# A change to a kernel

A Trainium2 kernel in raw Bass. Each change is traced through the code before it is run; then its result is given, and at the end why.

## The inputs

From the reference program:

~~~python
kernel_name = 'mk_conv_seq_d2_conv_nchw96_2a3662'
~~~

The reference program's inputs, by name, type and shape:

~~~text
x: float32 [32, 96, 56, 56]
L0_conv_conv_w: float32 [96, 1, 7, 7]
L0_conv_conv_b: float32 [96]
L0_conv_ln_g: float32 [96]
L0_conv_ln_b: float32 [96]
L0_conv_w1: float32 [96, 384]
L0_conv_b1: float32 [384]
L0_conv_w2: float32 [384, 96]
L0_conv_b2: float32 [96]
L0_conv_layer_scale: float32 [96, 1, 1]
L1_conv_gamma: float32 [96]
L1_conv_beta: float32 [96]
L1_conv_alpha: float32 []
L1_conv_ln1_g: float32 [96]
L1_conv_ln1_b: float32 [96]
L1_conv_in_proj_w: float32 [96, 384]
L1_conv_conv_w: float32 [192, 1, 3, 3]
L1_conv_conv_b: float32 [192]
L1_conv_x_proj_w: float32 [4, 38, 192]
L1_conv_dt_w: float32 [4, 192, 6]
L1_conv_dt_b: float32 [4, 192]
L1_conv_A_logs: float32 [768, 16]
L1_conv_Ds: float32 [768]
L1_conv_outnorm_g: float32 [192]
L1_conv_outnorm_b: float32 [192]
L1_conv_out_proj_w: float32 [192, 96]
~~~

## The kernel

This version passes the check below. Parts that the changes do not touch are left out, as marked.

~~~python
from contextlib import ExitStack
import concourse.bass as bass
from concourse import mybir
F32 = mybir.dt.float32
F32R = mybir.dt.float32r
ALU = mybir.AluOpType
ACT = mybir.ActivationFunctionType
C = 96
H = W = 56
PIX = H * W
ROWS = 8
RT = ROWS * W
NR = H // ROWS
STEPS = 2 * NR
# ... lines 15 to 17 left out
HALF = TAPS // 2
# ... lines 19 to 22 left out
CS = 8
WPX = CS * CS
NWX = W // CS
WPI = (H // CS) * NWX
TW = 8
TOK = TW * WPX
DN = 2 * C
NS = 16
# ... lines 31 to 57 stand in the diff
    return ap.rearrange("p (w i j) -> p w i j", i=CS, j=CS)
def turned(ap):
    return ap.rearrange("p (w i j) -> p w j i", i=CS, j=CS)
def layer0(nc, x, conv_w, conv_b, ln_g, ln_b, w1, b1, w2, b2, layer_scale, gamma, beta, alpha, act_d, base_d):
    NB = x.shape[0]
    ctx = ExitStack()
    with ctx:
        def sb(name, shape, dt=F32):
            return ctx.enter_context(nc.sbuf_tensor(name, shape, dt))
        def ps(name, shape):
            return ctx.enter_context(nc.psum_tensor(name, shape, F32))
        def sem(name):
            return ctx.enter_context(nc.semaphore(name))
# ... lines 71 to 76 left out
        sq = sb("sq", [C, RT])
# ... lines 78 to 85 left out
        scale = sb("scale", [C, 2, 2])
# ... lines 87 to 106 left out
        consts = sem("consts")
# ... lines 108 to 136 left out
        with nc.Block() as block:
# ... lines 138 to 140 left out
                def load(b, par):
                    one = pixels[bass.ds(b, 1)].rearrange("a c f -> (a c) f")
                    for cb in range(3):
                        for s in range(PROWS):
                            top = (HALF - s) * W
                            sp.dma_start(shifted[32 * s:32 * s + 32, par, cb, top:top + PIX],
                                         one[32 * cb:32 * cb + 32, :]).then_inc(img_in[par], 16)
                    sp.dma_start(image[:, par, :], one).then_inc(img_in[par], 16)
# ... lines 149 to 324 left out
            def _(dve):
# ... lines 326 to 443 left out
                        body(i)
# ... lines 445 to 471 stand in the diff
    with ctx:
        def sb(name, shape, dt=F32):
            return ctx.enter_context(nc.sbuf_tensor(name, shape, dt))
        def ps(name, shape):
            return ctx.enter_context(nc.psum_tensor(name, shape, F32))
# ... lines 477 to 483 stand in the diff
        xp_l = sb("xp_l", [128, 2, NJ, 128])
# ... lines 485 to 487 left out
        mean_y = sb("mean_y", [128, 128])
# ... lines 489 to 497 left out
        skip_l = sb("skip_l", [JB, NJ, JB])
# ... lines 499 to 503 left out
        eps1 = sb("eps1", [128, 1])
# ... lines 505 to 516 stand in the diff
        sp_r = sb("sp_r", [128, TOK])
        sp_a = sb("sp_a", [128, TOK])
# ... lines 519 to 534 stand in the diff
        pp = ps("pp", [128, TOK])
        wl, consts, a_exp_done, a_built, wfold, wbias, wbiased = [
            sem(n + "_1") for n in "wl consts a_exp_done a_built wfold wbias wbiased".split()]
        pp_ready, pp_read = sem("pp_ready"), sem("pp_read")
        (act_in, ln_done, rs_done, shifts, u_done, z_done) = [
            sem(n + "_1") for n in "act_in ln_done rs_done shifts u_done z_done".split()]
        (sp_exp, sp_ln, sp_act, sp_prod, sp_min, dl_done, hd_done, reset_done) = [
# ... lines 542 to 556 stand in the diff
        def has(t):
            return 0 <= t < NT if isinstance(t, int) else True
        def uses_before(b, name):
            at = [n for n, _ in PP].index(name)
            ahead = sum(off == 1 for _, off in PP)
# ... lines 562 to 572 left out
        def tile_of(b, name):
            return b + dict(PP)[name]
        def turned_by(T, f, j):
# ... lines 576 to 585 stand in the diff
            due = []
            for first, f, j in CHAINS:
                T = b + 1 - f - (first + lag) // STEPS1
# ... lines 589 to 593 left out
        with nc.Block() as block:
            @block.sync
            def _(sp):
                loads = []
                def load(dst, src):
                    loads.append(sp.dma_start(dst, src).then_inc(wl, 16))
                sp.wait_ge(consts, 2)
                load(in_l, in_w)
                load(lng[:, 0:1], ln_g.rearrange("(c a) -> c a", a=1))
# ... lines 603 to 611 stand in the diff
                    load(dsk[:], Ds.rearrange("(k j c) -> c k j", c=JB, j=NJ))
                    for part, (rows, first) in enumerate(PARTS):
                        its = slice(first, first + rows)
# ... lines 615 to 618 left out
                    for f in range(2):
                        for h in range(2):
                            k = f + 2 * h
                            top = JB * h
# ... lines 623 to 660 left out
                def shift_rows(b):
                    sp.wait_ge(pp_read, uses_before(b, "xin1") + 1)
                    for dy in range(3):
                        a, c = max(0, 1 - dy), CS - max(0, dy - 1)
                        for r in range(3):
                            src = xi[32 * r:32 * r + 32, :, :].rearrange("p m (w x) -> p (m w) x", x=WPX)
                            dst = xs[32 * dy:32 * dy + 32, 2 * r:2 * r + 2, :].rearrange("p m (w x) -> p (m w) x", x=WPX)
                            sp.dma_start(dst[:, :, a * CS:c * CS],
                                         src[:, :, (a + dy - 1) * CS:(c + dy - 1) * CS]).then_inc(shifts, 16)
# ... lines 670 to 726 stand in the diff
                        else:
# ... lines 728 to 738 stand in the diff
                with sp.Fori(1, NT - 2, 1) as b:
# ... lines 740 to 745 left out
            def _(pool):
                def fill_diag(dst, base, pattern, fill=1.0):
                    return nc.gpsimd.affine_select(out=dst, in_=dst, compare_op=ALU.not_equal, fill=fill, base=base,
                                                   pattern=pattern, channel_multiplier=1)
# ... lines 750 to 758 left out
                fill_diag(ident[:], 0, [[-1, 128]]).then_inc(consts, 1)
                n += 2
                for h in range(2):
                    fill_diag(pick_b[:, NS * h:NS * h + NS], -(JB * h + ROW_B), [[-1, NS]]).then_inc(consts, 1)
                    n += 1
# ... lines 764 to 785 stand in the diff
                    nc.gpsimd.tensor_tensor(sp_y[:], sp_y[:], sp_w[:], ALU.mult).then_inc(sp_prod, 1)
# ... lines 787 to 794 left out
                def times_u(T, f, j):
# ... lines 796 to 803 left out
                    if f == 0:
                        nc.gpsimd.tensor_tensor(dd[:, 1, :], dd[:, 0, :], u[:, j, :], ALU.mult).then_inc(hd_done, 1)
                    else:
                        nc.gpsimd.tensor_tensor(windows(dd[:, 1, :]), windows(dd[:, 0, :]), turned(u[:, j, :]),
                                                ALU.mult).then_inc(hd_done, 1)
                def reset(T, f, j):
# ... lines 810 to 816 stand in the diff
                    pool.wait_ge(z_done, T + 1)
                    nc.gpsimd.tensor_tensor(yf[:], yf[:], z[:], ALU.mult).then_inc(g_done, 1)
# ... lines 819 to 837 left out
            def _(pe):
# ... lines 839 to 841 left out
                for m in range(2):
                    nc.tensor.matmul(pp[0:C, m:m + 1], in_l[:, C * m:C * m + C], lng[:, 1:2], start=True, stop=True)
                for part, (rows, first) in enumerate(PARTS):
                    last = nc.tensor.matmul(pp[0:rows, 2 + part:3 + part], in_l[:, DN + first:DN + first + rows],
# ... lines 846 to 893 stand in the diff
                    before = uses_before(b, name)
                    if not (isinstance(before, int) and before == 0):
                        pe.wait_ge(pp_read, before)
# ... lines 897 to 931 left out
                def steps_of(b, f, j):
                    free_bank(b, f"s{f}{j}")
                    nc.tensor.matmul(pp[:], dt_l[:, f, j, :], xd[:, f, :], start=True, stop=True).then_inc(pp_ready, 1)
# ... lines 935 to 951 stand in the diff
                    for part, (rows, _) in enumerate(PARTS):
                        last = nc.tensor.matmul(pp[:], mean_y[0:rows, :], yf[0:rows, part, :], start=part == 0, stop=part == 1)
                    last.then_inc(pp_ready, 1)
                def y_var(b):
# ... lines 956 to 962 stand in the diff
# ... lines 963 to 968 left out
                def front(b, p):
                    if has(b + 1):
# ... lines 971 to 978 left out
                        if p in S_XD:
                            x_dbl(b, S_XD.index(p))
# ... lines 981 to 994 stand in the diff
                        ahead, f, j = DUT[p]
                        if has(b + ahead):
                            inputs_turned(b, b + ahead, f, j)
                    if p in S_BT:
                        f = S_BT[p]
                        if has(b + 1 - f):
# ... lines 1001 to 1014 stand in the diff
# ... lines 1015 to 1019 left out
            def _(act):
# ... lines 1021 to 1025 left out
                nc.scalar.activation(xbias[:], pp[0:C, 0:2], ACT.Copy).then_inc(wbiased, 1)
                for part, (rows, _) in enumerate(PARTS):
                    nc.scalar.activation(zbias[0:rows, part:part + 1], pp[0:rows, 2 + part:3 + part],
                                         ACT.Copy).then_inc(wbiased, 1)
                act.wait_ge(wbiased, 3)
# ... lines 1031 to 1047 stand in the diff
                    nc.scalar.activation(sq[0:C, :], pp[0:C, :], ACT.Square).then_inc(pp_read, 1)
                def x_scale(b):
                    act.wait_ge(pp_ready, uses_before(b, "var") + 1)
                    nc.scalar.activation(sq[0:C, :], pp[0:C, :], ACT.Ln, bias=eps1[0:C, 0:1]).then_inc(ln_done, 1)
                    act.wait_ge(ln_done, b + 2)
                    nc.scalar.activation(pp[0:C, :], sq[0:C, :], ACT.Exp, scale=-0.5).then_inc(rs_done, 1)
                def x_in(b, m):
                    act.wait_ge(pp_ready, uses_before(b, f"xin{m}") + 1)
                    nc.scalar.activation(xi[0:C, m, :], pp[0:C, :], ACT.Identity, bias=xbias[:, m:m + 1]).then_inc(pp_read, 1)
                def conv_out(b, part):
                    act.wait_ge(pp_ready, uses_before(b, f"cv{part}") + 1)
# ... lines 1059 to 1065 stand in the diff
                        last = nc.scalar.activation(u[JB:128, j, :], rev(pp[rows, :], TOK), ACT.Identity,
                                                    bias=cbias[rows, part:part + 1])
                    last.then_inc(pp_read, 1)
# ... lines 1069 to 1076 left out
                def xd_out(b, f):
# ... lines 1078 to 1080 left out
                    for h in range(2):
                        rows = slice(JB * h, JB * h + JB)
                        src = rev(pp[rows, :], TOK) if h else pp[rows, :]
# ... lines 1084 to 1102 left out
                def logarithms(T, f, j):
# ... lines 1104 to 1108 left out
                    nc.scalar.activation(sp_w[:], sp_w[:], ACT.Exp, scale=-SP_P).then_inc(sp_act, 1)
                def inputs_turned(b, T, f, j):
# ... lines 1111 to 1136 stand in the diff
                    act.wait_ge(yln_done, b)
                    nc.scalar.activation(pp[:], sq[:], ACT.Exp, scale=-0.5).then_inc(yrs_done, 1)
                def y_affine(b, part):
                    rows, _ = PARTS[part]
                    act.wait_ge(pp_read, uses_before(b, "yvar") + 1)
                    nc.scalar.activation(yf[0:rows, part, :], yf[0:rows, part, :], ACT.Identity,
# ... lines 1143 to 1152 stand in the diff
                            logarithms(T, f, j)
                        if p in DUT:
# ... lines 1155 to 1167 stand in the diff
                                y_scale(b)
# ... lines 1169 to 1196 left out
            def _(dve):
                dve.wait_ge(wl, N_WLOADS * 16)
                dve.wait_ge(consts, N_CONSTS)
                nc.vector.tensor_scalar(in_g[:], in_l, lng[:, 0:1], None, ALU.mult)
                nc.vector.tensor_tensor(cw[:], eye3[:].unsqueeze(1).broadcast_to([C, 6 * NJ, 32]),
                                        cw_t[:].rearrange("p b x -> p (b x)").unsqueeze(2).broadcast_to([C, 6 * NJ, 32]),
# ... lines 1203 to 1227 stand in the diff
                    nc.vector.scalar_tensor_tensor(sp_y[:], sp_y[:], SP_LEAST, sp_a[:], ALU.max,
                                                   ALU.min).then_inc(sp_min, 1)
                def normalise(b):
                    dve.wait_ge(rs_done, b + 2)
# ... lines 1232 to 1242 left out
                def output(b):
                    dve.wait_ge(pp_ready, uses_before(b, "yout") + 1)
                    dve.wait_ge(base_in, b * 16)
                    nc.vector.scalar_tensor_tensor(res[:], pp[0:C, :], alp[:, 0:1], res[:], ALU.mult,
# ... lines 1247 to 1256 stand in the diff
                            if p == S_TAKEN:
# ... lines 1258 to 1275 left out
def program(nc, ap, out):
    NB = out.shape[0]
    act_d = nc.dram_tensor("act_d", (C, NB * PIX), F32, kind="Internal").ap()
    base_d = nc.dram_tensor("base_d", (C, NB * PIX), F32, kind="Internal").ap()
# ... lines 1280 to 1286 stand in the diff
    import concourse.bacc as bacc
    from concourse.bass_utils import run_bass_kernel_spmd
    nc = bacc.Bacc("TRN2", target_bir_lowering=False, num_devices=1)
    arrays, ap = {}, {}
    for name, value in inputs.items():
        a = np.ascontiguousarray(value)
        if a.ndim == 0:
# ... lines 1294 to 1299 left out
~~~

## The check

Each version is built for the chip and then run in the instruction-level simulator with its race detector on. The run must end, and the outputs must be finite and agree with the reference within bounds. A version can fail by a data race, a semaphore race, a deadlock, NaN or inf, wrong values, a read of memory that it has not written, or a refusal by the build. The simulator fills memory that was never written with NaN and refuses most reads of bytes that still belong to an earlier tile.

## Change 1, to the kernel above

~~~diff
--- before.py
+++ after.py
@@ -31,27 +31,29 @@
 RK = 6
 JB = 64
 NJ = DN // JB
-NQ = 2
-MQ = NS // NQ
-STEP = 1024
-SPU = TW * JB * MQ // STEP
-PHASE_J = [0, 0, 1, 2, 1, 2]
-PHASE_H = [0, 1, 0, 0, 1, 1]
-LAST_UNIT = [1, 4, 5]
+JC = 32
+NJC = DN // JC
+NG = 128 // JC
+MG = NS // NG
+WPS = TW // 2
+STEP = WPS * MG * WPX
+TQ = 32
+NE = WPX // TQ
+PHASE_J = [0, 1, 0, 1, 2, 3, 2, 3, 4, 5, 4, 5]
+PHASE_H = [0, 0, 1, 1] * 3
+LAST_STEP = [18, 22]
 UPP = len(PHASE_J)
-SPP = UPP * SPU
+SPP = 2 * UPP
 UNITS = 2 * UPP
 STEPS1 = 2 * SPP
-LAST_OF_H = [3, 5]
+INPUTS = 2 * NE * NG
 LNEPS = 1e-5
 ROOT_RESET = 2.0 ** 45
 A_LEAST = 1e-20
 SP_B, SP_P = 5 / 6, 0.6
 SP_SHIFT = 2.0 ** -21
 SP_LEAST = 2.0 ** -80
-NSLOT = 3
-TQ = 32
-CALLS = 8
+NSLOT = 6
 def rev(ap, n):
     return ap[:, n - 1::-1]
 def windows(ap):
@@ -445,27 +447,24 @@
                 body(NB // 2 - 1, last=True)
                 finish(NB // 2 - 1, 1)
 ROW_ONE, ROW_B, ROW_C = RK, 16, 32
-N_WLOADS = 4 + 2 + 3 + 1 + 4 * 2 + 2 * 2 * NJ * 5
-N_CONSTS = 33
+N_WLOADS = 4 + 4 + 3 + 1 + 4 * 2 + 2 * 2 * NJ * 5
+N_CONSTS = 31 + 128 // TQ
 PARTS = [(2 * JB, 0), (JB, 2 * JB)]
-PP = [("cen", 1), ("yf0", -1), ("s10", 0), ("var", 1), ("d02", 0), ("yf1", -1), ("ymean", -1), ("s11", 0), ("d10", 0),
+PP = [("cen", 1), ("var", 1), ("s10", 0), ("yf1", -1), ("d02", 0), ("ymean", -1), ("s11", 0), ("d10", 0),
       ("xin0", 1), ("xin1", 1), ("yvar", -1), ("s12", 0), ("d11", 0), ("cv0", 1), ("d12", 0), ("cv1", 1),
       ("xd0", 1), ("xd1", 1), ("s00", 1), ("z0", 1), ("z1", 1), ("yout", -1), ("s01", 1), ("d00", 1),
-      ("s02", 1), ("d01", 1)]
-S_CEN, S_VAR, S_NORM = 1, 5, 7
+      ("s02", 1), ("yf0", 0), ("d01", 1)]
+S_CEN, S_VAR, S_NORM = 1, 2, 4
 S_YF, S_YMEAN, S_TAKEN, S_YSQ, S_YVAR, S_SCALED, S_AFFINE, S_GATED, S_YOUT, S_OUT = (
-    [3, 8], 9, 11, 12, 15, 17, [19, 20], 21, 34, 36)
+    {46: (0, 0), 6: (-1, 1)}, 8, 10, 11, 15, 17, [19, 20], 21, 34, 36)
 S_XIN, S_CONV, S_SILU, S_XD, S_Z = [13, 14], [21, 26], 27, [28, 29], [32, 33]
 CHAINS = [(4, 1, 0), (11, 1, 1), (18, 1, 2), (31, 0, 0), (38, 0, 1), (45, 0, 2)]
 DUT = {12: (0, 1, 0), 20: (0, 1, 1), 25: (0, 1, 2), 40: (1, 0, 0), 47: (1, 0, 1), 7: (0, 0, 2)}
 L_LOG, L_PROD, L_MIN, L_U = 1, 2, 5, 5
 S_BT = {8: 1, 32: 0}
-BUILD = {0: (0, 1, 1), 2: (0, 1, 2), 4: (0, 1, 3),
-         12: (1, 0, 0), 14: (1, 0, 1), 17: (1, 0, 2), 18: (1, 0, 3), 21: (1, 1, 0),
-         24: (1, 1, 1), 26: (1, 1, 2), 28: (1, 1, 3),
-         36: (2, 0, 0), 38: (2, 0, 1), 41: (2, 0, 2), 42: (2, 0, 3), 45: (2, 1, 0)}
-S_YE = {14: (0, 0, 0), 26: (0, 0, 1), 30: (0, 0, 2), 38: (0, 1, 0), 2: (-1, 1, 1), 6: (-1, 1, 2)}
-LAG = 6
+BUILD = {18: (0, 0), 19: (0, 2), 20: (0, 1), 21: (0, 3), 22: (1, 0), 23: (1, 2), 24: (1, 1), 25: (1, 3)}
+S_YE = [10, 12, 18, 20, 26, 28]
+AHEAD, LAG = 4, 4
 def layer1(nc, ln_g, ln_b, in_w, conv_w, conv_b, xproj_w, dt_w, dt_b, A_logs, Ds, on_g, on_b, out_w, alpha,
            act_d, base_d, cd, out, NT):
     ctx = ExitStack()
@@ -477,7 +476,7 @@
         def sem(name):
             return ctx.enter_context(nc.semaphore(name))
         ident = sb("ident", [128, 128])
-        mask = sb("mask", [128, JB])
+        mask = sb("mask", [128, JC])
         mask_q = sb("mask_q", [128, TQ])
         pick_b = sb("pick_b", [128, 2 * NS])
         dt_l = sb("dt_l", [128, 2, NJ, 128])
@@ -505,12 +504,13 @@
         ones = sb("ones", [128, 1])
         resets = sb("resets", [128, TW])
         ones_up = sb("ones_up", [128, 1])
-        a_neg = sb("a_neg", [128, 4 * NJ, MQ])
+        a_neg = sb("a_neg", [128, 4 * NJC, MG])
         xa = sb("xa", [C, TOK])
         res = xa
         xc = sb("xc", [C, TOK])
         sq = sb("sq1", [128, TOK])
-        xi = sb("xi", [128, 2, TOK])
+        ye1 = sb("ye1", [128, 4, TOK])
+        xi = ye1[:, 0:2, :]
         xs = sb("xs", [C, 2 * NJ, TOK])
         u = sb("u", [128, NJ, TOK])
         xd = sb("xd", [128, 2, TOK])
@@ -519,16 +519,16 @@
         sp_y = sb("sp_y", [128, TOK])
         sp_w = sb("sp_w", [128, TOK])
         dd = sb("dd", [128, 2, TOK])
-        dl = sb("dl", [128, NJ, 2, TOK])
+        dl = sb("dl", [128, NJC, 2, TOK])
         du_t = sb("du_t", [128, NJ, TOK])
-        dg = sb("dg", [128, 2, SPU, NS * TQ])
-        cc = sb("cc", [128, 2, SPU, STEP])
-        state = sb("state", [128, NSLOT, TW, MQ * WPX])
-        ye0 = sb("ye0", [128, NJ, TOK])
+        dg = sb("dg", [128, 2, 4, NS * TQ])
+        cc = sb("cc", [128, 2, 2, STEP])
+        state = sb("state", [128, NSLOT, TW, MG * WPX])
+        ye0 = sb("ye0", [128, NJC, TOK])
         yf = sb("yf", [128, 2, TOK])
         zi = sb("zi", [128, 2, TOK])
         z = sb("z", [128, 2, TOK])
-        in_l = state[0:C, 0, 0, 0:4 * C]
+        in_l = state[0:C, 0, 0:2, :].rearrange("p w x -> p (w x)")[:, 0:4 * C]
         dbu = [ps(f"dbu{i}", [128, STEP]) for i in range(2)]
         yb = [ps(f"yb{i}", [128, TOK]) for i in range(2)]
         b_t = ps("b_t", [128, TOK])
@@ -542,15 +542,15 @@
             sem(n + "_1") for n in "sp_exp sp_ln sp_act sp_prod sp_min dl_done hd_done reset_done".split()]
         dl_in = [sem(f"dl_in{j}") for j in range(NJ)]
         cd_in = [sem(f"cd_in{f}") for f in range(2)]
-        cc_in = [[sem(f"cc_in{h}{s}") for s in range(SPU)] for h in range(2)]
+        cc_in = [[sem(f"cc_in{h}{s}") for s in range(2)] for h in range(2)]
         (bt_ready, dg_done, dbu_ready, da_done, scan_done, hc_done, ysum_done, ye_done) = [
             sem(n + "_1") for n in "bt_ready dg_done dbu_ready da_done scan_done hc_done ysum_done ye_done".split()]
         (ysq_done, yln_done, yrs_done, yaff_done, g_done, base_in, stored) = [
             sem(n + "_1") for n in "ysq_done yln_done yrs_done yaff_done g_done base_in stored".split()]
         SHIFTS = 9 * 16
-        DUPS = 4 * 16
-        CDS = 4 * 16
-        CCS = 2 * 16
+        DUPS = 4 * NG * 16
+        CDS = 4 * NG * 16
+        CCS = NG * 16
         STORES = TW * 16
         def later(t):
             return not (isinstance(t, int) and t == 0)
@@ -576,10 +576,14 @@
             name = f"d{f}{j}"
             return uses_before(T - dict(PP)[name], name)
         def unit(p):
-            f, of_phase = p // SPP, p % SPP // SPU
-            return f, PHASE_J[of_phase], PHASE_H[of_phase], p // SPU % NSLOT, p % SPU
-        def steps_before(T, f, of_phase):
-            return T * STEPS1 + f * SPP + of_phase * SPU
+            f, of_phase = p // SPP, p % SPP // 2
+            return f, PHASE_J[of_phase], PHASE_H[of_phase], p // 2 % NSLOT, p % 2
+        def block_of(ap, blk):
+            return ap[:, 128 * blk:128 * blk + 128]
+        def halves(ap):
+            return ap.rearrange("p (k x) -> p k x", k=2)
+        def by_place(ap):
+            return ap.rearrange("p (k q t) -> p q k t", k=2, t=WPX)
         def chain(T, f, j):
             return T * (2 * NJ) + f * NJ + j
         def chains_at(b, p, lag):
@@ -603,9 +607,9 @@
                 load(lng[:, 1:2], ln_b.rearrange("(c a) -> c a", a=1))
                 load(alp[:], alpha.partition_broadcast(C))
                 with nc.allow_non_contiguous_dma(reason="small weights, once"):
-                    for q in range(NQ):
-                        load(a_neg[JB * q:JB * q + JB, :, :],
-                             A_logs.rearrange("(g c) n -> c g n", c=JB)[:, :, MQ * q:MQ * q + MQ])
+                    for g in range(NG):
+                        load(a_neg[JC * g:JC * g + JC, :, :],
+                             A_logs.rearrange("(k c) n -> c k n", c=JC)[:, :, MG * g:MG * g + MG])
                     for dy in range(3):
                         load(cw_t[32 * dy:32 * dy + 32, :, :],
                              conv_w[:, 0, dy, :].rearrange("(b c) x -> c b x", c=32))
@@ -670,57 +674,54 @@
                 def both_halves(T, f, j):
                     sp.wait_ge(reset_done, chain(T, f, j) + 1)
                     for h in range(2):
-                        for q in range(NQ):
-                            sp.dma_start(dl[JB * q:JB * q + JB, j, h, :],
-                                         dd[JB * h:JB * h + JB, 0, :]).then_inc(dl_in[j], 16)
+                        for e in range(2):
+                            top = JB * h + JC * e
+                            for g in range(NG):
+                                sp.dma_start(dl[JC * g:JC * g + JC, 2 * j + e, h, :],
+                                             dd[top:top + JC, 0, :]).then_inc(dl_in[j], 16)
                 def c_out(b, f):
                     sp.wait_ge(pp_read, uses_before(b, f"xd{f}") + 1)
                     for h in range(2):
-                        for q in range(NQ):
-                            top = JB * h + ROW_C + MQ * q
-                            sp.dma_start(cd[f, h, q].rearrange("s v m t -> m (s v) t"),
-                                         xd[top:top + MQ, f, :].rearrange("m (w t) -> m w t", t=WPX)
-                                         ).then_inc(cd_in[f], 16)
+                        for g in range(NG):
+                            top = JB * h + ROW_C + MG * g
+                            for k in range(2):
+                                sp.dma_start(cd[f, h, g].rearrange("s (v k) m t -> k m (s v) t", k=2)[k],
+                                             halves(xd[top:top + MG, f, :])[:, k, :].rearrange("m (q t) -> m q t", t=WPX)
+                                             ).then_inc(cd_in[f], 16)
                 def c_rows(T, f, h, s):
                     phase = T * 2 + f
                     if h == 0 and s == 0:
                         sp.wait_ge(cd_in[f], T * CDS + CDS)
                     if later(phase):
-                        sp.wait_ge(hc_done, phase * SPP + (LAST_OF_H[h] * SPU + s + 1 - SPP))
-                    for q in range(NQ):
-                        sp.dma_start(cc[JB * q:JB * q + JB, h, s, :],
-                                     cd[f, h, q, s].rearrange("v m t -> (v m t)").partition_broadcast(JB)
+                        sp.wait_ge(hc_done, phase * SPP + (LAST_STEP[h] + s + 1 - SPP))
+                    for g in range(NG):
+                        sp.dma_start(cc[JC * g:JC * g + JC, h, s, :],
+                                     cd[f, h, g, s].rearrange("w m t -> (w m t)").partition_broadcast(JC)
                                      ).then_inc(cc_in[h][s], 16)
                 def body(b):
                     if has(b):
+                        c_rows(b, 0, 1, 0)
                         c_rows(b, 0, 1, 1)
                     if has(b - 1):
                         load_base(b)
                     if has(b):
-                        c_rows(b, 0, 1, 2)
-                        c_rows(b, 0, 1, 3)
                         both_halves(b, 0, 2)
                         both_halves(b, 1, 0)
-                        c_rows(b, 1, 0, 0)
                     if has(b + 1):
                         shift_rows(b)
                     if has(b):
-                        for s in range(1, SPU):
-                            c_rows(b, 1, 0, s)
                         both_halves(b, 1, 1)
+                        c_rows(b, 1, 0, 0)
+                        c_rows(b, 1, 0, 1)
                         c_rows(b, 1, 1, 0)
+                        both_halves(b, 1, 2)
                         c_rows(b, 1, 1, 1)
-                        both_halves(b, 1, 2)
-                        c_rows(b, 1, 1, 2)
-                        c_rows(b, 1, 1, 3)
                     if has(b + 1):
                         c_out(b, 0)
                     if has(b - 1):
                         store(b)
                     if has(b + 1):
                         both_halves(b + 1, 0, 0)
-                        c_rows(b + 1, 0, 0, 0)
-                        c_rows(b + 1, 0, 0, 1)
                     if has(b + 2):
                         if has(b - 1):
                             sp.wait_ge(stored, b * STORES)
@@ -728,11 +729,10 @@
                             sp.wait_ge(pp_ready, uses_before(b, "cen") + 1)
                         load_act(b + 2)
                     if has(b + 1):
-                        c_rows(b + 1, 0, 0, 2)
-                        c_rows(b + 1, 0, 0, 3)
+                        c_rows(b + 1, 0, 0, 0)
+                        both_halves(b + 1, 0, 1)
+                        c_rows(b + 1, 0, 0, 1)
                         c_out(b, 1)
-                        both_halves(b + 1, 0, 1)
-                        c_rows(b + 1, 0, 1, 0)
                 load_act(0)
                 body(-1)
                 body(0)
@@ -764,22 +764,24 @@
                 for i in range(4):
                     if i:
                         pool.wait_ge(consts, n)
-                    fill_diag(mask_q[:], -TQ * i, [[-1, TQ]]).then_inc(consts, 1)
+                    fill_diag(mask[:], -JC * i, [[-1, JC]]).then_inc(consts, 1)
                     n += 1
+                    if i < WPX * 2 // TQ:
+                        fill_diag(mask_q[:], -TQ * i, [[-1, TQ]]).then_inc(consts, 1)
+                        n += 1
                     if i < 3:
                         fill_diag(eye3[:], -32 * i, [[-1, 32]]).then_inc(consts, 1)
                         n += 1
                     if i < 2:
-                        fill_diag(mask[:], -JB * i, [[-1, JB]]).then_inc(consts, 1)
                         fill_diag(one_row[:], -(JB * i + ROW_ONE), [[0, 1]]).then_inc(consts, 1)
-                        n += 2
+                        n += 1
                 assert n == N_CONSTS
                 def times_c(b, p):
                     f, _, h, slot, s = unit(p)
                     pool.wait_ge(scan_done, b * STEPS1 + p + 1)
-                    if p % SPP < 2 * SPU:
+                    if p % SPP // 2 in (0, 2):
                         pool.wait_ge(cc_in[h][s], (b * 2 + f + 1) * CCS)
-                    its = state[:, slot, 2 * s:2 * s + 2, :].rearrange("p v x -> p (v x)")
+                    its = state[:, slot, WPS * s:WPS * s + WPS, :].rearrange("p w x -> p (w x)")
                     nc.gpsimd.tensor_tensor(its, its, cc[:, h, s, :], ALU.mult).then_inc(hc_done, 1)
                 def product(T, f, j):
                     pool.wait_ge(sp_act, chain(T, f, j) + 1)
@@ -810,7 +812,7 @@
                     phase = T * 2 + f
                     pool.wait_ge(hd_done, chain(T, f, j) + 1)
                     if later(phase):
-                        pool.wait_ge(da_done, phase * (UPP * MQ) + (LAST_UNIT[j] + 1 - UPP) * MQ)
+                        pool.wait_ge(da_done, phase * (UPP * MG) + (4 * j + 4 - UPP) * MG)
                     nc.gpsimd.tensor_tensor(dd[:, 0, 0::WPX], resets[:], resets[:], ALU.mult).then_inc(reset_done, 1)
                 def gate(T):
                     pool.wait_ge(yaff_done, T * 2 + 2)
@@ -846,48 +848,56 @@
                                             lng[:, 1:2], start=True, stop=True)
                 last.then_inc(wbias, 1)
                 pe.wait_ge(wbiased, 3)
-                def inputs(T, p):
-                    f, j, h, _, s = unit(p)
-                    phase = T * 2 + f
-                    if not (isinstance(T, int) and T == 0 and p < 2):
-                        pe.wait_ge(scan_done, T * STEPS1 + p - 1)
-                    if p % SPP < 2 * SPU:
-                        pe.wait_ge(dg_done, phase * (2 * SPU) + h * SPU + s + 1)
-                    if s == 0 and h == 0:
-                        pe.wait_ge(pp_read, turned_by(T, f, j) + 1)
-                    for e in range(2):
-                        if e:
-                            pe.wait_ge(dbu_ready, (T * STEPS1 + p) * CALLS + CALLS // 2)
+                def inputs(T, p, e):
+                    f, J, h, _, s = unit(p)
+                    phase, j = T * 2 + f, J // 2
+                    if e == 0:
+                        if not (isinstance(T, int) and T == 0 and p < 2):
+                            pe.wait_ge(scan_done, T * STEPS1 + p - 1)
+                        if p % SPP // 2 in (0, 2):
+                            pe.wait_ge(dg_done, phase * 8 + 4 * h + 2 * s + 2)
+                        if p % SPP % 8 == 0:
+                            pe.wait_ge(pp_read, turned_by(T, f, j) + 1)
+                    for k in range(2):
                         for v in range(2):
-                            its = slice(TQ * (2 * v + e), TQ * (2 * v + e) + TQ)
-                            for q in range(NQ):
-                                dst = dbu[p % 2][JB * q:JB * q + JB, TOK * v:TOK * v + TOK].rearrange("p (m t) -> p m t", t=WPX)
-                                nc.tensor.matmul(dst[:, :, TQ * e:TQ * e + TQ],
-                                                 du_t[its, j, 128 * s + JB * h:128 * s + JB * h + JB],
-                                                 dg[its, h, s, MQ * TQ * q:MQ * TQ * q + MQ * TQ].rearrange("p (m t) -> p m t", t=TQ),
-                                                 start=True, stop=True).then_inc(dbu_ready, 1)
+                            its = slice(JB * v + TQ * e, JB * v + TQ * e + TQ)
+                            for g in range(NG):
+                                dst = dbu[p % 2][JC * g:JC * g + JC, TOK * v + 256 * k:TOK * v + 256 * k + 256].rearrange(
+                                    "p (m t) -> p m t", t=WPX)
+                                col = 128 * (2 * k + s) + JB * h + JC * (J % 2)
+                                last = nc.tensor.matmul(dst[:, :, TQ * e:TQ * e + TQ], du_t[its, j, col:col + JC],
+                                                        dg[its, h, 2 * k + s, MG * TQ * g:MG * TQ * g + MG * TQ].rearrange(
+                                                            "p (m t) -> p m t", t=TQ), start=True, stop=True)
+                                if k == 1:
+                                    last.then_inc(dbu_ready, 1)
+                def first_halves_written(T, p):
+                    pe.wait_ge(dbu_ready, (T * STEPS1 + p) * INPUTS + INPUTS // NE)
                 def sum_states(T, p):
-                    f, j, h, slot, s = unit(p)
-                    bank = yb[(j + f) % 2]
-                    if s == 0:
-                        pe.wait_ge(hc_done, T * STEPS1 + p + SPU)
-                    if s == 0 and h == 0 and (later(T) or 3 * f + j > 1):
-                        pe.wait_ge(ye_done, T * (2 * NJ) + 3 * f + j - 1)
-                    for m in (2 * s, 2 * s + 1):
-                        src = state[:, slot, :, m * WPX:m * WPX + WPX]
-                        last = nc.tensor.matmul(bank[JB * (m % 2):JB * (m % 2) + JB, :].rearrange("p (w t) -> p w t", t=WPX),
-                                                mask[:], src[:, ::-1, ::-1] if h else src,
-                                                start=h == 0 and m < 2, stop=h == 1 and m >= MQ - 2)
-                        if m == 0 and h == 0 and f == 0:
-                            nc.tensor.matmul(bank[0:JB, :], skip_l[:, j, :], u[0:JB, j, :], start=False, stop=False)
+                    f, J, h, slot, s = unit(p)
+                    bank = yb[J % 2]
+                    pe.wait_ge(hc_done, T * STEPS1 + p + 1)
+                    if s == 0 and h == 0 and (later(T) or 6 * f + J > 1):
+                        pe.wait_ge(ye_done, T * (2 * NJC) + 6 * f + J - 1)
+                    at = 128 * (1 - s if h else s)
+                    skip = h == 0 and f == 0
+                    if skip:
+                        nc.tensor.matmul(halves(bank[0:JC, :])[:, :, at:at + 128],
+                                         skip_l[:, J // 2, JC * (J % 2):JC * (J % 2) + JC],
+                                         halves(u[0:JB, J // 2, :])[:, :, at:at + 128], start=s == 0, stop=False)
+                    for m in range(MG):
+                        src = state[:, slot, WPS * s:WPS * s + WPS, m * WPX:m * WPX + WPX].rearrange(
+                            "p (v k) t -> p k v t", k=2)
+                        dst = halves(bank[JC * m:JC * m + JC, :])[:, :, at:at + 128].rearrange("p k (v t) -> p k v t", t=WPX)
+                        last = nc.tensor.matmul(dst, mask[:], src[:, ::-1, ::-1, ::-1] if h else src,
+                                                start=h == 0 and s == 0 and not (skip and m == 0), stop=h == 1 and s == 1)
                     last.then_inc(ysum_done, 1)
                 def b_columns(T, f):
                     phase = T * 2 + f
                     pe.wait_ge(pp_read, uses_before(T - 1, f"xd{f}") + 1)
                     if later(phase):
-                        pe.wait_ge(dg_done, phase * (2 * SPU))
-                    for s in range(SPU):
-                        last = nc.tensor.matmul(b_t[:, 2 * NS * s:2 * NS * s + 2 * NS], xd[:, f, 128 * s:128 * s + 128],
+                        pe.wait_ge(dg_done, phase * 8)
+                    for blk in range(4):
+                        last = nc.tensor.matmul(b_t[:, 2 * NS * blk:2 * NS * blk + 2 * NS], block_of(xd[:, f, :], blk),
                                                 pick_b[:], start=True, stop=True)
                     last.then_inc(bt_ready, 1)
                 def free_bank(b, name):
@@ -935,17 +945,16 @@
                 def inputs_turned(b, T, f, j):
                     free_bank(b, f"d{f}{j}")
                     pe.wait_ge(hd_done, chain(T, f, j) + 1)
-                    for s in range(SPU):
-                        last = nc.tensor.transpose(pp[:, 128 * s:128 * s + 128], dd[:, 1, 128 * s:128 * s + 128], ident[:])
+                    for blk in range(4):
+                        last = nc.tensor.transpose(pp[:, 128 * blk:128 * blk + 128], block_of(dd[:, 1, :], blk), ident[:])
                     last.then_inc(pp_ready, 1)
-                def y_whole(b, part):
-                    T = b - 1
+                def y_whole(b, T, part):
                     free_bank(b, f"yf{part}")
-                    pe.wait_ge(ye_done, T * (2 * NJ) + 5 + part)
-                    for i, j in enumerate((0, 1) if part == 0 else (2,)):
-                        by_column = xi[:, j, :] if j < 2 else sq[:]
-                        nc.tensor.matmul(pp[JB * i:JB * i + JB, :], mask[:], ye0[:, j, :], start=True, stop=False)
-                        last = nc.tensor.matmul(pp[JB * i:JB * i + JB, :], mask[:], by_column, start=False, stop=True)
+                    pe.wait_ge(ye_done, T * (2 * NJC) + 10 + 2 * part)
+                    for i, J in enumerate((4, 5) if part else (0, 1, 2, 3)):
+                        by_column = ye1[:, J - 2 if part else J, :]
+                        nc.tensor.matmul(pp[JC * i:JC * i + JC, :], mask[:], ye0[:, J, :], start=True, stop=False)
+                        last = nc.tensor.matmul(pp[JC * i:JC * i + JC, :], mask[:], by_column, start=False, stop=True)
                     last.then_inc(pp_ready, 1)
                 def y_mean(b):
                     free_bank(b, "ymean")
@@ -956,7 +965,7 @@
                     free_bank(b, "yvar")
                     pe.wait_ge(ysq_done, b)
                     for part, (rows, _) in enumerate(PARTS):
-                        last = nc.tensor.matmul(pp[:], mean_y[0:rows, :], ye0[0:rows, 1 + part, :], start=part == 0,
+                        last = nc.tensor.matmul(pp[:], mean_y[0:rows, :], ye0[0:rows, 4 + part, :], start=part == 0,
                                                 stop=part == 1)
                     last.then_inc(pp_ready, 1)
                 def y_out(b):
@@ -981,14 +990,16 @@
                         if p in S_Z:
                             gate_in(b, S_Z.index(p))
                     if has(b - 1):
-                        if p in S_YF:
-                            y_whole(b, S_YF.index(p))
                         if p == S_YMEAN:
                             y_mean(b)
                         if p == S_YVAR:
                             y_var(b)
                         if p == S_YOUT:
                             y_out(b)
+                    if p in S_YF:
+                        back, part = S_YF[p]
+                        if has(b + back):
+                            y_whole(b, b + back, part)
                     for _, f, j in chains_at(b, p, 0):
                         steps_of(b, f, j)
                     if p in DUT:
@@ -1001,14 +1012,16 @@
                             b_columns(b + 1 - f, f)
                 def body(b):
                     for p in range(STEPS1):
-                        if p < STEPS1 - 1 and has(b):
-                            inputs(b, p + 1)
-                        if p == STEPS1 - 1 and has(b + 1):
-                            inputs(b + 1, 0)
-                        if p >= LAG and has(b):
-                            sum_states(b, p - LAG)
-                        if p < LAG and has(b - 1):
-                            sum_states(b - 1, p - LAG + STEPS1)
+                        T, q = (b, p + 1) if p < STEPS1 - 1 else (b + 1, 0)
+                        done = b if p >= LAG else b - 1
+                        if has(T):
+                            inputs(T, q, 0)
+                        if has(done):
+                            sum_states(done, (p - LAG) % STEPS1)
+                        elif has(T) and NE > 1:
+                            first_halves_written(T, q)
+                        if has(T) and NE > 1:
+                            inputs(T, q, 1)
                         front(b, p)
                 body(-1)
                 body(0)
@@ -1031,17 +1044,17 @@
                 act.wait_ge(a_built, 1)
                 act.wait_ge(wfold, 2)
                 def decays(T, p):
-                    f, j, h, slot, s = unit(p)
-                    U = p // SPU
-                    if s == 0:
-                        act.wait_ge(dl_in[j], (T * 2 + f + 1) * DUPS)
-                    if later(T) or U >= NSLOT:
-                        act.wait_ge(ysum_done, (T * UNITS + U - NSLOT) * SPU + s + 1)
+                    f, J, h, slot, s = unit(p)
+                    U = p // 2
+                    if p % SPP % 8 == 0:
+                        act.wait_ge(dl_in[J // 2], (T * 2 + f + 1) * DUPS)
+                    if s == 0 and (later(T) or U >= NSLOT):
+                        act.wait_ge(ysum_done, (T * UNITS + U - NSLOT) * 2 + 2)
                     k = f + 2 * h
                     for m in (2 * s, 2 * s + 1):
-                        nc.scalar.activation(state[:, slot, :, m * WPX:m * WPX + WPX],
-                                             dl[:, j, h, :].rearrange("p (w t) -> p w t", t=WPX), ACT.Exp,
-                                             scale=a_neg[:, k * NJ + j, m:m + 1]).then_inc(da_done, 1)
+                        nc.scalar.activation(state[:, slot, :, m * WPX:m * WPX + WPX].rearrange(
+                            "p (q k) t -> p q k t", k=2), by_place(dl[:, J, h, :]), ACT.Exp,
+                                             scale=a_neg[:, k * NJC + J, m:m + 1]).then_inc(da_done, 1)
                 def squares(b):
                     act.wait_ge(pp_ready, uses_before(b, "cen") + 1)
                     nc.scalar.activation(xc[:], pp[0:C, :], ACT.Copy)
@@ -1059,7 +1072,7 @@
                     js = (0, 1) if part == 0 else (2,)
                     if has(b) and later(b + 1):
                         act.wait_ge(hd_done, chain(b, 1, js[-1]) + 1)
-                        act.wait_ge(ysum_done, (b * UNITS + PHASE_J.index(js[-1])) * SPU + 1)
+                        act.wait_ge(ysum_done, (b * UNITS + PHASE_J.index(2 * js[-1] + 1)) * 2 + 2)
                     for i, j in enumerate(js):
                         rows = slice(JB * i, JB * i + JB)
                         nc.scalar.activation(u[0:JB, j, :], pp[rows, :], ACT.Identity, bias=cbias[rows, part:part + 1])
@@ -1111,26 +1124,24 @@
                     phase = T * 2 + f
                     act.wait_ge(pp_ready, uses_before(b, f"d{f}{j}") + 1)
                     if later(phase):
-                        act.wait_ge(dbu_ready, phase * (SPP * CALLS) + (LAST_UNIT[j] + 1 - UPP) * (SPU * CALLS))
+                        act.wait_ge(dbu_ready, phase * (SPP * INPUTS) + (8 * j + 8 - SPP) * INPUTS)
                     nc.scalar.activation(du_t[:, j, :], pp[:], ACT.Copy).then_inc(pp_read, 1)
-                def y_bank(T, f, j):
-                    act.wait_ge(ysum_done, (T * UNITS + UPP * f + LAST_UNIT[j] + 1) * SPU)
-                    if f == 1 and j == 0 and has(T + 1):
+                def y_bank(T, f, J):
+                    act.wait_ge(ysum_done, T * STEPS1 + SPP * f + 2 * (UPP - PHASE_J[::-1].index(J)))
+                    if f == 1 and J == 0 and has(T + 1):
                         act.wait_ge(shifts, (T + 2) * SHIFTS)
                     if f == 0:
-                        nc.scalar.activation(ye0[:, j, :], yb[j % 2][:], ACT.Copy).then_inc(ye_done, 1)
+                        nc.scalar.activation(ye0[:, J, :], yb[J % 2][:], ACT.Copy).then_inc(ye_done, 1)
                     else:
-                        if j == 2 and has(T + 2):
-                            act.wait_ge(rs_done, T + 3)
-                        dst = xi[:, j, :] if j < 2 else sq[:]
-                        nc.scalar.activation(windows(dst), turned(yb[(j + 1) % 2][:]), ACT.Copy).then_inc(ye_done, 1)
+                        nc.scalar.activation(windows(ye1[:, J if J < 4 else J - 2, :]), turned(yb[J % 2][:]),
+                                             ACT.Copy).then_inc(ye_done, 1)
                 def y_whole(b, part):
                     rows, _ = PARTS[part]
                     act.wait_ge(pp_ready, uses_before(b, f"yf{part}") + 1)
                     nc.scalar.activation(yf[0:rows, part, :], pp[0:rows, :], ACT.Copy).then_inc(pp_read, 1)
                 def y_squares(b):
                     act.wait_ge(pp_read, uses_before(b, "ymean") + 1)
-                    nc.scalar.activation(ye0[:, 1:3, :], yf[:], ACT.Square).then_inc(ysq_done, 1)
+                    nc.scalar.activation(ye0[:, 4:6, :], yf[:], ACT.Square).then_inc(ysq_done, 1)
                 def y_scale(b):
                     act.wait_ge(pp_ready, uses_before(b, "yvar") + 1)
                     nc.scalar.activation(sq[:], pp[:], ACT.Ln, bias=eps1[:, 0:1]).then_inc(yln_done, 1)
@@ -1143,10 +1154,10 @@
                                          scale=og[0:rows, part:part + 1], bias=ob[0:rows, part:part + 1]).then_inc(yaff_done, 1)
                 def body(b):
                     for p in range(STEPS1):
-                        if p < STEPS1 - SPU and has(b):
-                            decays(b, p + SPU)
-                        if p >= STEPS1 - SPU and has(b + 1):
-                            decays(b + 1, p + SPU - STEPS1)
+                        if p < STEPS1 - AHEAD and has(b):
+                            decays(b, p + AHEAD)
+                        if p >= STEPS1 - AHEAD and has(b + 1):
+                            decays(b + 1, p + AHEAD - STEPS1)
                         for _, f, j in chains_at(b, p, 0):
                             softplus(b, f, j)
                         for T, f, j in chains_at(b, p, L_LOG):
@@ -1155,13 +1166,16 @@
                             ahead, f, j = DUT[p]
                             if has(b + ahead):
                                 inputs_turned(b, b + ahead, f, j)
-                        if p in S_YE:
-                            back, f, j = S_YE[p]
+                        for f in range(2):
+                            for J, due in enumerate(S_YE):
+                                T = b - (due + SPP * f) // STEPS1
+                                if (due + SPP * f) % STEPS1 == p and has(T):
+                                    y_bank(T, f, J)
+                        if p in S_YF:
+                            back, part = S_YF[p]
                             if has(b + back):
-                                y_bank(b + back, f, j)
+                                y_whole(b, part)
                         if has(b - 1):
-                            if p in S_YF:
-                                y_whole(b, S_YF.index(p))
                             if p == S_YSQ:
                                 y_squares(b)
                             if p == S_YVAR:
@@ -1203,25 +1217,25 @@
                                         ALU.mult)
                 nc.vector.tensor_reduce(dsum[:], dsk[:].rearrange("p k j -> p j k"), mybir.AxisListType.X, ALU.add).then_inc(wfold, 1)
                 dve.wait_ge(wfold, 1)
-                nc.vector.tensor_tensor(skip_l[:], mask[0:JB, :].unsqueeze(1).broadcast_to([JB, NJ, JB]),
+                nc.vector.tensor_tensor(skip_l[:], ident[0:JB, 0:JB].unsqueeze(1).broadcast_to([JB, NJ, JB]),
                                         dsum[:].unsqueeze(2).broadcast_to([JB, NJ, JB]), ALU.mult).then_inc(wfold, 1)
                 dve.wait_ge(a_exp_done, 1)
                 nc.vector.tensor_scalar(a_neg[:], a_neg[:], A_LEAST, -1.0, ALU.max, ALU.mult).then_inc(a_built, 1)
-                def diagonals(T, f, h, s):
+                def diagonals(T, f, h, blk):
                     phase = T * 2 + f
                     dve.wait_ge(bt_ready, phase + 1)
                     if later(phase):
-                        dve.wait_ge(dbu_ready, phase * (SPP * CALLS) + (LAST_OF_H[h] * SPU + s + 1 - SPP) * CALLS)
-                    nc.vector.tensor_tensor(dg[:, h, s, :].rearrange("p (n t) -> p n t", t=TQ),
-                                            b_t[:, 2 * NS * s + NS * h:2 * NS * s + NS * h + NS].unsqueeze(2).broadcast_to(
-                                                [128, NS, TQ]),
+                        dve.wait_ge(dbu_ready, phase * (SPP * INPUTS) + (LAST_STEP[h] + blk % 2 + 1 - SPP) * INPUTS)
+                    col = 2 * NS * blk + NS * h
+                    nc.vector.tensor_tensor(dg[:, h, blk, :].rearrange("p (n t) -> p n t", t=TQ),
+                                            b_t[:, col:col + NS].unsqueeze(2).broadcast_to([128, NS, TQ]),
                                             mask_q[:].unsqueeze(1).broadcast_to([128, NS, TQ]), ALU.mult).then_inc(dg_done, 1)
                 def scan(b, p):
                     _, _, _, slot, s = unit(p)
                     if s == 0:
-                        dve.wait_ge(da_done, (b * UNITS + p // SPU + 1) * MQ)
-                    dve.wait_ge(dbu_ready, (b * STEPS1 + p + 1) * CALLS)
-                    its = state[:, slot, 2 * s:2 * s + 2, :].rearrange("p v x -> p (v x)")
+                        dve.wait_ge(da_done, (b * UNITS + p // 2 + 1) * MG)
+                    dve.wait_ge(dbu_ready, (b * STEPS1 + p + 1) * INPUTS)
+                    its = state[:, slot, WPS * s:WPS * s + WPS, :].rearrange("p w x -> p (w x)")
                     nc.vector.tensor_tensor_scan(its, its, dbu[p % 2][:], 0.0, ALU.mult, ALU.add).then_inc(scan_done, 1)
                 def lesser(T, f, j):
                     dve.wait_ge(sp_prod, chain(T, f, j) + 1)
@@ -1247,10 +1261,13 @@
                                                    ALU.add).then_inc(pp_read, 1)
                 def body(b):
                     for p in range(STEPS1):
-                        if p in BUILD:
-                            ahead, h, s = BUILD[p]
-                            if has(b + ahead // 2):
-                                diagonals(b + ahead // 2, ahead % 2, h, s)
+                        for first, f in ((0, 1), (SPP, 0), (-SPP, 1)):
+                            if p - first in BUILD:
+                                T = b + 1 if first == SPP else b
+                                if first < 0:
+                                    f = 0
+                                if has(T):
+                                    diagonals(T, f, *BUILD[p - first])
                         if has(b + 1) and p == S_NORM:
                             normalise(b)
                         if has(b - 1):
@@ -1280,7 +1297,7 @@
     alpha = ap["L1_conv_alpha"]
     layer0(nc, ap["x"], *[ap["L0_conv_" + n] for n in _L0], ap["L1_conv_gamma"], ap["L1_conv_beta"], alpha,
            act_d, base_d)
-    cd = nc.dram_tensor("cd", (2, 2, NQ, SPU, 2, MQ, WPX), F32, kind="Internal").ap()
+    cd = nc.dram_tensor("cd", (2, 2, NG, 2, WPS, MG, WPX), F32, kind="Internal").ap()
     layer1(nc, *[ap["L1_conv_" + n] for n in _L1], alpha, act_d, base_d, cd, out, NB * PIX // TOK)
 def kernel(**inputs):
     import numpy as np
~~~

### Trace

1. The hunks in order.
 - Constants: JC=32, NJC=6, NG=4, MG=4, WPS=4, STEP=1024, NE=2, SPP=24, STEPS1=48, INPUTS=16, NSLOT=6.
 - PP and the S_ tables: `yf0` moves to offset 0; S_VAR, S_NORM, BUILD, S_YE and LAG=4 change.
 - Tiles: `mask`, `a_neg`, `dl`, `ye0`, `cc` and `state` change shape; `ye1` is new and `xi` is a view of it; `in_l` spans two rows of `state`.
 - Semaphores: cc_in is 2x2; DUPS=CDS=256, CCS=64.
 - Helpers and SP: a_neg loads, dl copies, cd stores, cc loads, new SP order.
 - Pool: constant fills, times_c, reset.
 - PE: inputs split by `e`, sum_states per step, y_whole.
 - ACT: decays, y_bank and y_whole placement.
 - DVE: skip_l from ident, diagonals, scan. DRAM: cd shape.

2. Load and constant counts. N_WLOADS replaces 2 by 4, matching `for g in range(NG)`. The old fills in the shown loop give 4+3+2+2=11, leaving 22 of 33. The new ones give 4 (mask), 4 (mask_q, since 64*2//32=4), 3 and 2: 13, total 35 = 31+128//32. `assert n == N_CONSTS` holds. skip_l reads `ident[0:JB, 0:JB]`, filled under the `consts` count on which DVE waits.

3. Space. state is 3*16 KiB before and 6*8 KiB after; dg is equal; cc falls 16 KiB; dl rises 12, ye0 6, xi to ye1 4. Net growth is about 6 KiB. Some tiles are left out, so the exact total cannot be formed; the printed large ones leave room below about 208 KiB. PSUM: dbu 4 banks, yb 2, b_t 1, pp 1: 8.

4. Do the window numbers agree? `by_place` puts window 4k+q at place 2q+k. Step s takes places 4s..4s+3, so place 4s+2v+k holds window 4k+2s+v. inputs uses block 2k+s and partitions 64v+32e, which is window 2(2k+s)+v, the same. It writes dbu at 512v+256k, i.e. place 2v+k. c_out stores half k, q=2s+v at `s (v k)`: equal. For h=1, sum_states reverses k, v and t: 7-(4k+2s+v) = 4(1-k)+2(1-s)+(1-v), and `at = 128 * (1 - s ...)` supplies the middle term. This closes.

5. Semaphore sums. inputs increments only for `k == 1`: 2 v * 4 g = 8 per e, 16 per step = INPUTS. Decays give 4 per unit = MG. both_halves issues 2*2*4=16 DMAs = DUPS/16; c_out 2*4*2=16 = CDS/16; c_rows 4 = CCS/16. All waits on dl_in, cd_in and cc_in are for whole phase totals. For dl_in, the next batch follows `reset`, which waits for da_done of units through 4j+3, decays that have already passed the earlier dl_in wait.

6. Row tiles in one PSUM bank. e=0 and e=1 write one dbu bank from different row tiles, which the Trainium skill on PSUM says software must keep apart. The old code waited on dbu_ready between them. Now, where sum_states does not run, `first_halves_written` waits for (T*48+p)*16+8, exactly the e=0 half. Where it runs, is there an order? Its four matmuls use `mask[:]` with 128 rows and outputs at 32m, m=0..3. Each occupies every row group of column group m, so the e=0 tile (row 2v, column g) meets a full-row matmul in column g before e=1 can enter. The Trainium skill's TensorE page says that matmuls start and complete in program order. Within one e, v picks different banks, and both k share a row tile. The order rests on the full-row matmuls; how the checker models this is not visible in the code. A residual risk, no fault shown.

7. written-bits in yb. J0, f=0, h=0, s=0: skip has start=True on quadrant 0, columns 0-127 and 256-383; m=0 then accumulates there. At s=1 skip has start=False onto cleared columns 128-255 and 384-511, so it overwrites; m=0 adds. Quadrants 1-3 start at s=0. h=1 adds everywhere. For f=1, m=0 starts itself. All 512 columns and 128 partitions are written before `y_bank`.

8. yb reuse. y_bank for J=0 waits for ysum_done 6 (last unit 2); for J=1, 8. sum_states of J=2 at step 8 waits for ye_done T*12+6f+1, the J=0 copy. Copies run at p=10,12,18,20,26,28, then 34,36,42,44, then 2 and 4 of the next body, so their count is monotone.

9. State slots. 24 units over 6 slots divides evenly. Decay unit U waits for ysum_done (T*24+U-6)*2+2, both steps of the old owner. At ACT p this is PE step p-7, summed at PE p-3: no cycle. sum_states waits for hc_done of its own step, times_c for scan_done, scan for da_done.

10. dbu and dg reuse. inputs(p) waits for scan p-2. BUILD order 0,2,1,3 makes `dg_done ... 4*h+2*s+2` cover blocks s and 2+s. Rewriting at DVE p=18 waits for inputs of step 18, issued at PE p=17 and needing only scan 16. At p=22 it needs step 22, issued at PE p=21 with scan 20. For f=0 the eight builds fall at p=42..47 and then 0,1. The last pair is needed at step 5. b_columns at p=32 needs the f=1 set, finished at DVE p=25. No cycle.

11. ye1, xi and ye0. J4 and J5 of f=1 overwrite ye1[2,3], read by y_whole part 0. PE reads these at p=46 after ye_done T*12+10, and ACT itself waits for the yf0 pp_ready at 46, before J4 at p=2. x_in at 13,14 overwrites ye1[0,1] after that same wait. y_bank J0 at 34 waits for `shifts`, so xi has been copied. y_squares writes ye0[4:6] at 11 after yf1's pp_ready at 6; y_scale waits for yvar before J4 rewrites ye0 at 26. Does writing yf[0] at 46 hit y_out of the former tile? y_out is at PE p=34, ahead of yf0's matmuls, whose pp_ready ACT awaits.

12. pp order. The PE sites run 1,2,4,6,7,8,11,...,45,46,47, which is the new PP order, yf0 between s02 and d01. The rest of uses_before is left out; the printed part derives its counts from PP.

13. SP order. c_out(b,0) follows c_rows(b,1,1,1), whose wait is the whole preceding phase's hc_done (23+1-24=0), so old cd[0] reads have landed. c_out(b,1) follows hc_done through step 19 of f=1, past steps 4 and 5 where h=1's cc_in was consumed. cc rows are rewritten after steps 18+s and 22+s, the last uses. both_halves(b,1,2) waits behind c_rows(b,1,1,0) at step 22 but is needed only by decays at ACT p=36 and by step_size at Pool p=36. No circle appears.

14. du_t waits through step 8j+7, conv_out through the skip of J=3 (step 11) or J=5 (step 19): each covers the last reader. `in_l` needs 384 of its 512 elements and is contiguous.

15. Weighing: no failing line was found. The riskiest new access is the e=1 write into a dbu bank without its own wait, closed by the full-row matmuls of sum_states or by `first_halves_written`. Next come the unseen uses_before and the SBUF total. The forecast is that the version passes.

Verdict before the run: it passes the check (chance of passing: 72 in 100).

### Result

The version failed with a data race.

~~~text
PsumBankConflict: PSUM bank conflict (core 0): PE WRITE(dbu1) and the earlier PE WRITE(dbu1) both use PSUM bank 2, partitions 0-31, and nothing orders them: the earlier instruction is PE instruction #8063 and engine PE is only synchronized with PE instructions through #8038. PSUM collision: two Tensor Engine matmuls from different row tiles (stationary operands at SBUF partitions 0 and 32, tiling mode 32x32) write the same PSUM bank quadrant (partitions 0-31 and 0-31) without ordering. The PE array runs different row tiles of one tiling mode concurrently; on trn2 this is NRT error 1004 (PSUM_COLLISION) at 4 or more fp32 columns per matmul and silently wrong sums at 1-2 columns.
Prior Instruction I-6943 :  PE Matmult out=[dt.float32@dbu1_set+256:[[1024, 32], [64, 4], [1, 32]]] in=[dt.float32@dg_set+3584:[[4096, 32], [1, 128]], dt.float32@du_t_set+448:[[1536, 32], [1, 32]]] start_tensor_calc=True stop_tensor_calc=True tile_size=(32, 32) tile_position=(0, 0)  update:S[dbu_ready_1]++1
Current Instruction I-6957 :  PE Matmult out=[dt.float32@dbu1_set+32:[[1024, 32], [64, 4], [1, 32]]] in=[dt.float32@dg_set+133632:[[4096, 32], [1, 128]], dt.float32@du_t_set+49344:[[1536, 32], [1, 32]]] start_tensor_calc=True stop_tensor_calc=True tile_size=(32, 32) tile_position=(32, 0) 
~~~

## Trying a fix

Step 6 named this pair and left it as a residual risk: PE #8063, I-6943 at rows 0, and I-6957 at rows 32 both write bank 2, partitions 0-31. `sum_states` gives no wait between them, with PE synchronized only through #8038. The repair needs `first_halves_written` on both paths.

~~~diff
--- before.py
+++ after.py
@@ -1019,5 +1019,5 @@
                         if has(done):
                             sum_states(done, (p - LAG) % STEPS1)
-                        elif has(T) and NE > 1:
+                        if has(T) and NE > 1:
                             first_halves_written(T, q)
                         if has(T) and NE > 1:
~~~

Every `e=1` half now follows a wait for eight increments past the earlier steps, exactly what the `k == 1` matmuls of `e=0` give. Those matmuls are already issued and need nothing later, so no circle arises, and no increment changes. The reported offsets fit step 5, the first with `sum_states` between the halves; steps 0 to 4 took the waiting path. A second fault later in the run, in left-out waits or bank counts, remains possible. Chance of passing: 85 in 100.

The patched version passed the check.

The run confirms that waiting after `sum_states` too removes the reported conflict and that no other fault shows in the check; the patched version was not run on a chip. It cures the fault and gives up only the chance for an `e=1` half to start before its `e=0` half has completed. Cause: "`sum_states` gives no wait between them" is loose to the point of false: it waits on `hc_done`, and at times on `ye_done`, but neither covers these `e=0` writes. No other printed place needs the same mend.

## Why change 1 failed

The Trainium skill's PSUM page decides it: different row tiles must not access one bank at the same time, and software has to order them. Before the change, the `if e:` wait on `dbu_ready` did so at every step. On a chip, unordered writes of this size give error 1004; whether the full-row matmuls in between would keep these two apart there was not run.

The trace in hindsight. Step 6 reached the right place and closed it wrongly: "the e=0 tile (row 2v, column g) meets a full-row matmul in column g before e=1 can enter". That a full-row matmul holds back a later row tile was assumed. The cited TensorE page gives in-order starts and completions, yet shows matmuls of different row tiles starting about 4 ns apart and running together, so program order is not separation.

The printed code showed the hole, since the new wait sits in an `elif`. For body 0, trips p=0 to 3 take it because `has(-1)` is false; p=4 does not. Step 6 had seen that this path has no wait of its own; its error was to accept the full-row matmuls in place of one.

Step 15 repeats the false closure. Step 5's count of 8 increments per half holds, and the wait in the patched version rests on it.

To carry over. When a wait between two TensorE row tiles of one tiling mode that write one PSUM bank and quadrant is moved into a conditional branch, find the first trip on which the branch is not taken; intervening matmuls and program order do not replace the wait under this checker.
